# A change to a kernel

A Trainium2 kernel in raw Bass. Each change is traced through the code before it is run; then its result is given, and at the end why.

## The inputs

The reference program's inputs, by name, type and shape:

~~~text
L0_attn_x: float32 [4, 512, 256]
L0_attn_W_q: float32 [256, 256]
L0_attn_W_k: float32 [256, 256]
L0_attn_W_v: float32 [256, 256]
L0_attn_W_o: float32 [256, 256]
L0_ffn_Wr: float32 [256, 12]
L0_ffn_br: float32 [12]
L0_ffn_w1: float32 [12, 256, 640]
L0_ffn_b1: float32 [12, 640]
L0_ffn_w2: float32 [12, 640, 256]
L0_ffn_b2: float32 [12, 256]
L0_ffn_Wp1: float32 [256, 128]
L0_ffn_bp1: float32 [128]
L0_ffn_Wp2: float32 [128, 1]
L0_ffn_bp2: float32 [1]
L1_attn_kv_k: float32 [32, 128, 256]
L1_attn_kv_v: float32 [32, 128, 256]
L1_attn_Wq: float32 [256, 256]
L1_attn_Wo: float32 [256, 256]
L1_ffn_gate_w: float32 [8, 256]
L1_ffn_w_gate: float32 [8, 256, 176]
L1_ffn_w_up: float32 [8, 256, 176]
L1_ffn_w_down: float32 [8, 176, 256]
L1_ffn_shgate_w: float32 [256]
L1_ffn_shw_gate: float32 [256, 352]
L1_ffn_shw_up: float32 [256, 352]
L1_ffn_shw_down: float32 [352, 256]
~~~

## The kernel

This version passes the check below. Parts that the changes do not touch are left out, as marked.

~~~python
from contextlib import ExitStack
import concourse.bass as bass
from concourse import mybir
F32 = mybir.dt.float32
F32R = mybir.dt.float32r
BF16 = mybir.dt.bfloat16
U32 = mybir.dt.uint32
I32 = mybir.dt.int32
ACT = mybir.ActivationFunctionType
ALU = mybir.AluOpType
X = mybir.AxisListType.X
P = 128
D = 256
KD = D // P
NB = 4
S = 512
NT = NB * S // P
TB = S // P
# ... lines 19 to 22 left out
KEYS = 4096
NKT = KEYS // P
HG = 4
NG = HEADS // HG
PARTS = 3
SIDE = 6
ROWS = SIDE * DH + PARTS
# ... lines 30 to 37 left out
def build(nc, a, out):
    with ExitStack() as ctx:
# ... lines 40 to 42 left out
        def sem(name):
            return ctx.enter_context(nc.semaphore(name))
        ps = ctx.enter_context(nc.psum_tensor("banks", [P, 8, 512], F32))
# ... lines 46 to 48 left out
        ident = sb("ident", [P, P])
# ... lines 50 to 61 left out
        x_loaded = [sem(f"x_loaded{h}") for h in range(2)]
        setup_done, qkv_in, load_w = sem("setup_done"), sem("qkv_in"), sem("load_w")
        step = sem("vector_step")
        def sems(names):
            return [sem(n) for n in names.split()]
        def clear(*used):
            with nc.Block() as block:
                @block.gpsimd
                def _(pool):
                    for s in used[0::4]:
                        pool.sem_clear(s)
                @block.sync
                def _(sp):
                    for s in used[1::4]:
                        sp.sem_clear(s)
                @block.scalar
                def _(act):
                    for s in used[2::4]:
                        act.sem_clear(s)
                @block.vector
                def _(dve):
                    for s in used[3::4]:
                        dve.sem_clear(s)
        class Chain:
            def __init__(self, dve):
                self.dve, self.n = dve, 0
            def __call__(self, ins):
                ins.then_inc(step, 1)
                self.n += 1
            def wait(self):
                self.dve.wait_ge(step, self.n)
        def f32(t):
            return t.bitcast(F32)
        class Lane:
            def __init__(self, tag, bank, xn, xnT, stack):
# ... lines 97 to 101 left out
                self.stats_done, self.aggr_done, self.var_done, self.rstd_done, self.norm_done, self.turned, self.taken = self.norm_sems = (
                    [sem(n + tag) for n in ("ln_stats", "ln_aggr", "ln_var", "ln_rstd", "ln_norm", "ln_turned", "ln_taken")])
        def norm_stats(dve, n, rows, L):
            for t in range(TB):
                nc.vector.bn_stats(L.stats[:, t, :], rows(t)).then_inc(L.stats_done, 1)
            dve.wait_ge(L.stats_done, TB * (n + 1))
            for t in range(TB):
                nc.vector.bn_aggr(L.meanvar[:, t, :], L.stats[:, t, :]).then_inc(L.aggr_done, 1)
            dve.wait_ge(L.aggr_done, TB * (n + 1))
            nc.vector.tensor_scalar(L.vareps[:], L.meanvar[:, :, 1], EPS, None, ALU.add).then_inc(L.var_done, 1)
        def norm_apply(dve, n, rows, L):
            dve.wait_ge(L.rstd_done, n + 1)
            if n:
                dve.wait_ge(L.turned, n)
            for t in range(TB):
                nc.vector.tensor_scalar(L.xn[:, t, :], rows(t), L.meanvar[:, t, 0:1], L.rstd[:, t:t + 1],
                                        ALU.subtract, ALU.mult).then_inc(L.norm_done, 1)
        def norm_vector(dve, n, rows, L):
            norm_stats(dve, n, rows, L)
            norm_apply(dve, n, rows, L)
        def norm_pool(pool, n, L):
            pool.wait_ge(L.var_done, n + 1)
            nc.gpsimd.tensor_tensor(L.rstd[:], L.vareps[:], mhalf[:], ALU.pow).then_inc(L.rstd_done, 1)
        def norm_scalar(act, n, L):
            act.wait_ge(L.turned, n + 1)
            for k in range(KD):
                nc.scalar.copy(L.xnT[:, k, :], ps[:, L.bank + k, :]).then_inc(L.taken, 1)
        def turn_tile(pe, n, t, L):
            pe.wait_ge(L.norm_done, TB * n + t + 1)
            for k in range(KD):
                mm = nc.tensor.transpose(ps[:, L.bank + k, t * P:(t + 1) * P], L.xn[:, t, k * P:(k + 1) * P], ident[:])
            if t == TB - 1:
                mm.then_inc(L.turned, 1)
        def norm_tensor(pe, n, L):
            for t in range(TB):
                turn_tile(pe, n, t, L)
        main = Lane("", 0, xn, xnT, ctx)
# ... lines 139 to 171 left out
        with ExitStack() as l0:
# ... lines 173 to 189 left out
            def split_expert(eng, ops, i, done, before):
                ops.tensor_copy(w1h[i][:], w1f[:]).then_inc(done, 1)
                ops.tensor_copy(w2h[i][:], w2f[:]).then_inc(done, 1)
                eng.wait_ge(done, before + 2)
                ops.tensor_tensor(w1l[i][:], w1f[:], f32(w1h[i][:]), ALU.subtract).then_inc(done, 1)
                ops.tensor_tensor(w2l[i][:], w2f[:], f32(w2h[i][:]), ALU.subtract).then_inc(done, 1)
# ... lines 196 to 200 left out
            with nc.Block() as block:
                @block.sync
                def _(sp):
                    load_x(sp, 0)
                    for w, n in ((wq, "L0_attn_W_q"), (wk, "L0_attn_W_k"), (wv, "L0_attn_W_v")):
                        sp.dma_start(w[:], a[n].rearrange("(k p) e -> p k e", p=P)).then_inc(qkv_in, 16)
                    load_x(sp, 1)
                    for w, n in ((wo, "L0_attn_W_o"), (wr, "L0_ffn_Wr"), (wp1, "L0_ffn_Wp1"), (wqt, "wqT"), (wot, "woT")):
                        sp.dma_start(w[:], a[n].rearrange("(k p) e -> p k e", p=P)).then_inc(load_w, 16)
                    sp.dma_start(b1[:], a["b1T"]).then_inc(load_w, 16)
                    sp.dma_start(b2[:], a["L0_ffn_b2"]).then_inc(load_w, 16)
                    sp.dma_start(br[:], a["L0_ffn_br"].partition_broadcast(P)).then_inc(load_w, 16)
                    sp.dma_start(bp1[:], a["L0_ffn_bp1"].rearrange("(p o) -> p o", o=1)).then_inc(load_w, 16)
                    sp.dma_start(wp2[:], a["L0_ffn_Wp2"]).then_inc(load_w, 16)
                    sp.dma_start(bp2[:], a["L0_ffn_bp2"].partition_broadcast(P)).then_inc(load_w, 16)
                    load_expert(sp, 0, expert0_in)
                @block.gpsimd
                def _(pool):
                    nc.gpsimd.memset(ident[:], 0.0).then_inc(setup_done, 1)
                    pool.wait_ge(setup_done, 1)
                    nc.gpsimd.affine_select(out=ident[:], in_=ident[:], compare_op=ALU.not_equal, fill=1.0, base=0,
                                            pattern=[[-1, P]], channel_multiplier=1).then_inc(setup_done, 1)
                    nc.gpsimd.iota(iota_i[:], pattern=[[1, E0]], base=0, channel_multiplier=0).then_inc(setup_done, 1)
                @block.vector
                def _(dve):
                    nc.vector.memset(ones[:], 1.0)
                    dve.wait_ge(setup_done, 3)
                    nc.vector.tensor_copy(iota[:], iota_i[:])
                    nc.vector.memset(mhalf[:], -0.5)
            with ExitStack() as at:
                scale = float(D) ** -0.5
                class AttnLane(Lane):
                    def __init__(self, c):
# ... lines 234 to 242 left out
                        (self.q_mm, self.k_mm, self.v_mm, self.score_mm, self.pT_mm, self.pv_mm, self.proj_mm, self.route_mm,
                         self.q_taken, self.k_taken, self.v_taken, self.nmax_done, self.p_done, self.pT_act, self.pT_dve,
                         self.o_taken, self.rrec_done, self.x_done, self.xh_done) = self.attn_sems = sems(" ".join(n + tag for n in (
                             "q_mm k_mm v_mm score_mm pT_mm pv_mm proj_mm route_mm q_taken k_taken v_taken nmax_done "
                             "p_done pT_act pT_dve o_taken rrec_done x_done xh_done").split()))
                lanes = [AttnLane(c) for c in range(2)]
                assert NB % 2 == 0
                with nc.Fori(0, NB // 2) as b2i:
                    def rows_of(c):
                        return lambda t: x[:, bass.ds(2 * TB * b2i + TB * c + t, 1), :].rearrange("p o d -> p (o d)")
                    with nc.Block() as block:
                        @block.gpsimd
                        def _(pool):
                            for L in lanes:
                                norm_pool(pool, 0, L)
                            for L in lanes:
                                norm_pool(pool, 1, L)
                        @block.tensor
                        def _(pe):
# ... lines 262 to 267 left out
                            def qkv(L):
                                B = L.bank
                                pe.wait_ge(L.taken, KD)
# ... lines 271 to 273 left out
                                for i in range(TB):
                                    if i % 2 == 0:
                                        pe.wait_ge(L.q_taken, i // 2 + 1)
# ... lines 277 to 291 left out
                            def turn_probs(L):
                                pe.wait_ge(L.p_done, TB)
                                for kb in range(TB):
                                    for i in range(TB):
                                        mm = nc.tensor.transpose(ps[:, L.bank + kb, i * P:(i + 1) * P],
                                                                 L.pm[:, i, kb * P:(kb + 1) * P], ident[:])
# ... lines 298 to 315 left out
                            def router(L):
                                pe.wait_ge(L.taken, 2 * KD)
# ... lines 318 to 324 left out
                            norm_tensor(pe, 0, one)
                            norm_tensor(pe, 0, two)
# ... lines 327 to 338 left out
                            norm_tensor(pe, 1, one)
                            norm_tensor(pe, 1, two)
# ... lines 341 to 343 left out
                        def _(act):
                            for L in lanes:
                                norm_scalar(act, 0, L)
                            for L in lanes:
                                for m in range(KD):
                                    act.wait_ge(L.q_mm, m + 1)
                                    nc.scalar.activation(L.qT[:, m, :], ps[:, L.bank + 2 + m, :], ACT.Copy,
                                                         scale=scale).then_inc(L.q_taken, 1)
# ... lines 352 to 364 left out
                            for c, L in enumerate(lanes):
                                norm_scalar(act, 1, L)
# ... lines 367 to 369 left out
                        def _(dve):
                            dve.wait_ge(x_loaded[0], 16)
                            for c, L in enumerate(lanes):
                                norm_vector(dve, 0, rows_of(c), L)
# ... lines 374 to 390 left out
                            for c, L in enumerate(lanes):
                                rows = rows_of(c)
                                dve.wait_ge(L.rrec_done, 1)
                                for i in range(TB):
                                    dve.wait_ge(L.proj_mm, i // 2 + 1)
                                    nc.vector.scalar_tensor_tensor(out=rows(i), in0=ps[:, L.bank + 2 + i // 2, (i % 2) * D:(i % 2 + 1) * D],
                                                                   scalar=L.rrec[:, i:i + 1], in1=rows(i),
                                                                   op0=ALU.mult, op1=ALU.add).then_inc(L.x_done, 1)
                                dve.wait_ge(L.x_done, TB)
                                norm_vector(dve, 1, rows, L)
# ... lines 401 to 411 left out
                    clear(*[s for L in lanes for s in L.norm_sems + L.attn_sems])
            with ExitStack() as ex:
# ... lines 414 to 427 left out
                ksp = sb("ksp", [P, PARTS, KD, KC], BF16, ex)
                second_in, total_ready, chosen_ready, z_ready, ez_ready, count_mm, cw_done, cw_turned, cw_taken, bias_mm = sems(
                    "second_in total_ready chosen_ready z_ready ez_ready count_mm cw_done cw_turned cw_taken bias_mm")
                with nc.Block() as block:
                    @block.sync
                    def _(sp):
                        sp.wait_ge(first_split, 4)
                        load_expert(sp, 1, second_in)
                    @block.gpsimd
                    def _(pool):
                        pool.wait_ge(expert0_in, 32)
                        split_expert(pool, nc.gpsimd, 0, first_split, 0)
                    @block.tensor
                    def _(pe):
                        pe.wait_ge(total_ready, 1)
                        nc.tensor.matmul(ps[:, 0, 0:2 * E0], ones[:], total[:], start=True, stop=True).then_inc(count_mm, 1)
                        pe.wait_ge(cw_done, 1)
                        for t in range(NT):
                            mm = nc.tensor.transpose(ps[0:E0, 1 + t // 4, (t % 4) * P:(t % 4 + 1) * P], cw[:, t, :], ident[:])
                            if t % 4 == 3:
                                mm.then_inc(cw_turned, 1)
                        pe.wait_ge(cw_taken, 4)
                        for t in range(NT):
                            mm = nc.tensor.matmul(ps[:, t // 2, (t % 2) * D:(t % 2 + 1) * D], cwT[:, t * P:(t + 1) * P], b2[:],
                                                  start=True, stop=True)
                            if t % 2:
                                mm.then_inc(bias_mm, 1)
                    @block.vector
                    def _(dve):
                        ch = Chain(dve)
# ... lines 458 to 491 left out
                    def _(act):
                        act.wait_ge(z_ready, 1)
                        nc.scalar.activation(ez[:], z[:], ACT.Exp).then_inc(ez_ready, 1)
                        act.wait_ge(z_ready, 2)
                        nc.scalar.activation(etop[:], dtop[:], ACT.Exp).then_inc(ez_ready, 1)
                        for c in range(4):
                            act.wait_ge(cw_turned, c + 1)
                            nc.scalar.copy(cwT[:, c * S:(c + 1) * S], ps[0:E0, 1 + c, :]).then_inc(cw_taken, 1)
                        for j in range(1, NT // 2, 2):
                            act.wait_ge(bias_mm, j + 1)
                            nc.scalar.copy(acc[:, 2 * j:2 * j + 2, :], ps[:, j, :])
                clear(step)
# ... lines 504 to 511 left out
                def expert_pair(e0, more, k0):
                    with nc.Block() as block:
                        @block.sync
                        def _(sp):
# ... lines 516 to 520 left out
                            for n in range(times):
# ... lines 522 to 524 left out
                                for s in range(PARTS):
# ... lines 526 to 529 left out
                            sp.wait_ge(keys_out, 16 * PARTS * times)
# ... lines 531 to 535 left out
                        def _(pool):
                            pool.wait_ge(second_in, 32)
                            split_expert(pool, nc.gpsimd, 1, weights_split, 0)
                            for n in range(KPAIR if more else KEYS // KC - KPAIR * (E0 // 2 - 1)):
                                pool.wait_ge(keys_in, 16 * (n + 1))
                                if n:
                                    pool.wait_ge(keys_out, 16 * PARTS * n)
                                for s in range(PARTS):
                                    nc.gpsimd.tensor_copy(ksp[:, s], kf[:]).then_inc(key_parts, 1)
                                    if s < PARTS - 1:
# ... lines 546 to 586 left out
                        def _(act):
                            for n in range(NI * STEPS):
                                act.wait_ge(hidden_mm, n + 1)
                                if n >= 2:
                                    act.wait_ge(parts_done, n - 1)
                                bias = b1[:, bass.ds((e0 + n // (NI * NB)) * NI + n % NI, 1)]
                                nc.scalar.activation(hf[:, n % 2, :], ps[:, n % 4, :], ACT.Relu, bias=bias).then_inc(relu_done, 1)
# ... lines 594 to 627 left out
                    clear(*pair_sems)
# ... lines 629 to 635 left out
        gate_in = sem("gate_in")
# ... lines 637 to 642 left out
        def take_logits(ch, bank, taken):
            lg = ps[:, bank, 0:TB * 16].rearrange("p (i e) -> p i e", e=16)
            ch(nc.vector.tensor_copy(zs[:], lg[:, :, E1]))
            nc.vector.tensor_copy(z[:, 0:TB, 0:E1], lg[:, :, 0:E1]).then_inc(taken, 1)
# ... lines 647 to 665 left out
            ch(nc.vector.reciprocal(comb[:, :, E1], ezs[:]))
        with ExitStack() as l1:
            kst = [sb(f"kst{i}", [ROWS, HG, KEYS], BF16, l1) for i in range(2)]
            qst = [sb(f"qst{i}", [ROWS, HG, S], BF16, l1) for i in range(NB)]
            vnext = sb("vnext", [P, NKT, HG * DH], F32, l1)
            vcur = sb("vcur", [P, NKT, HG, VC], F32, l1)
            pring = sb("pring", [P, 2 * HG, S], F32, l1)
            osb = sb("osb", [P, S], F32, l1)
            orec = sb("orec", [P, TB, HG], F32, l1)
            maxp = sb("maxp", [P, HG, TB, KEYS // 512], F32, l1)
            mneg = sb("mneg", [P, HG * TB], F32, l1)
            mres = sb("mres", [HG * TB, P], F32, l1)
            mrow = sb("mrow", [HG * TB, PARTS, P], BF16, l1)
            q_loaded = [sem(f"q_loaded{i}") for i in range(NB)]
            v_loaded = sem("v_loaded")
# ... lines 681 to 687 stand in the diff
                    sp.dma_start(kst[i][s * DH:(s + 1) * DH], src).then_inc(done, 16)
            def load_values(sp, g):
                sp.dma_start(vnext[:], a["v"].rearrange("(t p) d -> p t d", p=P)[:, :, bass.ds(g * HG * DH, HG * DH)]
                             ).then_inc(v_loaded, 16)
            def load_queries(sp, i, g):
                for s in range(SIDE):
                    src = qparts[Q_PART[s]].rearrange("(h r) c -> r h c", r=DH)[:, bass.ds(g * HG, HG), i * S:(i + 1) * S]
                    sp.dma_start(qst[i][s * DH:(s + 1) * DH], src).then_inc(q_loaded[i], 16)
            def load_maxima(sp, i):
                for s in range(PARTS):
                    sp.dma_start(qst[i][SIDE * DH + s:SIDE * DH + s + 1].rearrange("o h s -> o (h s)"),
                                 mrow[:, s, :]).then_inc(rows_in, 16)
            NU = TB * (KEYS // 512) * (HG // 2)
            def max_unit(u, i, keys, base):
                qt, kb, hp = u // 16, (u % 16) // 2, u % 2
                for jj in range(2):
                    j = 2 * hp + jj
                    mm = nc.tensor.matmul(ps[:, base + jj, :], qst[i][0:SIDE * DH, j, qt * P:(qt + 1) * P],
                                          keys[0:SIDE * DH, j, kb * 512:(kb + 1) * 512], start=True, stop=True)
                return mm
# ... lines 708 to 710 left out
            def max_total():
                return nc.vector.tensor_reduce(mneg[:], maxp[:].rearrange("p h t k -> p (h t) k"), X, ALU.max, negate=True)
            with ExitStack() as qs:
                qf = sb("qf", [P, KD, S], F32, qs)
                qsp = sb("qsp", [P, PARTS, KD, S], BF16, qs)
                def residual(dve, b):
                    for t in range(TB * b, TB * b + TB):
                        nc.vector.scalar_tensor_tensor(out=x[:, t, :], in0=acc[:, t, :], scalar=fac[:, b:b + 1],
                                                       in1=x[:, t, :], op0=ALU.mult, op1=ALU.add).then_inc(x_done, 1)
                def half_queries(m):
                    for k in range(KD):
                        mm = nc.tensor.matmul(ps[:, 2 + m, :], wqt[:, k, m * P:(m + 1) * P], xnT[:, k, :],
                                              start=(k == 0), stop=(k == KD - 1))
                    mm.then_inc(q_mm, 1)
                def take_queries(act, n):
                    for m in range(KD):
                        if n:
# ... lines 728 to 736 stand in the diff
                            ops.tensor_copy(qsp[:, s, m], qf[:, m]).then_inc(q_split, 1)
                            if s < PARTS - 1:
# ... lines 739 to 768 stand in the diff
                    @block.tensor
                    def _(pe):
                        for m in range(KD):
                            for b in range(NB):
                                mm = nc.tensor.matmul(ps[:, 0, m * NB + b:m * NB + b + 1], xn[:, b, m * P:(m + 1) * P],
                                                      ones[:, 0:1], start=True, stop=True)
                        mm.then_inc(phi_mm, 1)
                        pe.wait_ge(step, 1)
                        for m in range(KD):
                            mm = nc.tensor.matmul(ps[:, 1, 0:NB], wp1[:, m, :], pooled[:, m * NB:(m + 1) * NB],
                                                  start=(m == 0), stop=(m == KD - 1))
# ... lines 780 to 795 stand in the diff
                        dve.wait_ge(phi_mm, 1)
                        ch(nc.vector.tensor_scalar(pooled[:], ps[:, 0, 0:KD * NB], 1.0 / S, None, ALU.mult))
                        dve.wait_ge(phi_mm, 2)
                        ch(nc.vector.tensor_scalar(hp[:], ps[:, 1, 0:NB], bp1[:, 0:1], 0.0, ALU.add, ALU.max))
                        ch.wait()
                        ch(nc.vector.tensor_scalar(gp[:], hp[:], wp2[:, 0:1], None, ALU.mult))
                        dve.wait_ge(phi_mm, 3)
                        ch(nc.vector.tensor_scalar(phi[:], ps[:, 2, 0:NB], bp2[:, 0:1], None, ALU.add))
                        dve.wait_ge(ephi_done, 1)
                        ch(nc.vector.tensor_scalar(ephi[:], ephi[:], 1.0, None, ALU.add))
                        ch.wait()
                        ch(nc.vector.reciprocal(phi[:], ephi[:]))
                        ch.wait()
                        ch(nc.vector.tensor_scalar(fac[:], phi[:], 0.7, -0.8, ALU.is_gt, ALU.mult))
# ... lines 810 to 877 stand in the diff
                        max_total().then_inc(max_done, 1)
                        dve.wait_ge(max_turned, 1)
                        src = ps[0:HG * TB, 0, 0:P]
                        for s in range(PARTS):
                            w = nc.vector.tensor_copy(mrow[:, s, :], src)
                            if s < PARTS - 1:
                                ch(w)
                                ch.wait()
                                ch(nc.vector.tensor_tensor(mres[:], src, mrow[:, s, :], ALU.subtract))
                                ch.wait()
                                src = mres[:]
                        w.then_inc(rows_ready, 1)
                clear(step, v_loaded, *q_loaded, *maxima_sems, *main.norm_sems)
            wgf, wuf = (sb(n, [P, KD, W1C], F32, l2, "right") for n in ("wgf", "wuf"))
# ... lines 892 to 896 left out
            def schedule(nexts):
                plan = [[] for _ in range(NB * NKT)]
                for i, nxt in enumerate(nexts):
                    end = (i + 1) * NKT - AHEAD
                    begin = i * NKT - (AHEAD if i else 0)
                    if nxt is not None:
                        for u in range(NU):
                            plan[begin + u * (end - begin) // NU].append(("max", nxt, u))
# ... lines 905 to 913 left out
            def run_scores(g, last):
# ... lines 915 to 918 left out
                with nc.Block() as block:
                    @block.sync
                    def _(sp):
# ... lines 922 to 934 left out
                        for i in range(NB):
                            if nexts[i] is not None:
                                sp.wait_ge(rows_ready, i + 1)
                                load_maxima(sp, nexts[i])
                                sp.wait_ge(rows_in, 16 * PARTS * (i + 1))
                            if not last and i < NB - 1:
                                sp.wait_ge(score_mm, NKT * HG * (i + 1))
# ... lines 942 to 944 left out
                        else:
                            for i in range(NB - 1):
                                sp.wait_ge(q_loaded[i], 16 * SIDE)
                            sp.wait_ge(stage_in, 16 * SIDE)
                            sp.wait_ge(v_loaded, 16)
                    @block.gpsimd
                    def _(pool):
                        for n in range(PIECES):
                            tiles = slice(n * NKT // PIECES, (n + 1) * NKT // PIECES)
                            nc.gpsimd.tensor_copy(vcur[:, tiles, :, 0:DH], vnext[:, tiles, :].rearrange("p t (h d) -> p t h d", h=HG)
                                                  ).then_inc(values_moved, 1)
                        if last:
                            norm_pool(pool, 0, main)
                    @block.tensor
                    def _(pe):
                        units = 0
                        def scores(i, kt, j):
                            n = (i * NKT + kt) * HG + j
# ... lines 963 to 966 left out
                            nc.tensor.matmul(ps[:, n % 3, :], kst[0][:, j, kt * P:(kt + 1) * P], qst[i][:, j, :],
                                             start=True, stop=True).then_inc(score_mm, 1)
                        def values(i, kt):
# ... lines 970 to 972 left out
                            pe.wait_ge(exp_done, HG * (G + 1))
                            if kt == 0 and i:
                                pe.wait_ge(sums_taken, i)
                            for j in range(HG):
                                mm = nc.tensor.matmul(ps[32 * j:32 * j + VC, 7, :], vcur[:, kt, j, :],
                                                      pring[:, (G % 2) * HG + j, :], start=(kt == 0), stop=(kt == NKT - 1))
                            mm.then_inc(value_mm, 1)
                        def front_products(pe, n, bank):
                            if n in (2, 4, 6):
                                pe.wait_ge(unit_taken, units)
                            if n in (0, 1):
                                for t in range(TB):
                                    mm = nc.tensor.transpose(ps[:, bank, t * P:(t + 1) * P], acc[:, t, n * P:(n + 1) * P], ident[:])
                            elif n in (2, 3):
# ... lines 987 to 990 left out
                            elif n in (4, 5):
                                pe.wait_ge(main.norm_done, TB)
                                for t in range(TB):
                                    mm = nc.tensor.transpose(ps[:, bank, t * P:(t + 1) * P], xn[:, t, (n - 4) * P:(n - 3) * P], ident[:])
# ... lines 995 to 999 left out
                        def unit(kind, i, u):
# ... lines 1001 to 1004 left out
                            if kind == "max":
                                if u == 0 and i == 0:
                                    pe.wait_ge(stage_in, 16 * SIDE)
                                    pe.wait_ge(q_loaded[0], 16 * SIDE)
                                if units < 16 and u % 2 == 0:
                                    pe.wait_ge(keys_moved, u // 2 * 512 // (KEYS // PIECES) + 1)
                                if u == 0 and i == NB - 1:
                                    pe.wait_ge(q_loaded[i], 16 * SIDE)
                                mm = max_unit(u, i, kst[1 if i == 0 else 0], base)
                            elif kind == "front":
                                mm = front_products(pe, u, base)
                            elif kind == "turn_max":
                                pe.wait_ge(max_done, nth(i))
                                mm = nc.tensor.transpose(ps[0:HG * TB, base, 0:P], mneg[:], ident[:])
                            else:
                                pe.wait_ge(sums_taken, i + 1)
                                for t in range(TB):
                                    mm = nc.tensor.transpose(ps[:, base, t * P:(t + 1) * P], osb[:, t * P:(t + 1) * P], ident[:])
                            mm.then_inc(unit_mm, 1)
                            units += 1
                        for i in range(NB):
                            if i:
                                pe.wait_ge(rows_in, 16 * PARTS * i)
                            for kt in range(NKT):
# ... lines 1029 to 1040 left out
                                elif i:
# ... lines 1042 to 1045 left out
                    def _(act):
                        for n in range(NB * NKT * HG):
                            G = n // HG
                            act.wait_ge(score_mm, n + 1)
                            if G >= 2 and n % HG == 0:
                                act.wait_ge(value_mm, G - 1)
                            nc.scalar.activation(pring[:, n % (2 * HG), :], ps[:, n % 3, :], ACT.Exp,
                                                 scale=float(DH) ** -0.5).then_inc(exp_done, 1)
                            if last and n == ((NB - 1) * NKT + EXPS) * HG:
                                route_exps(act)
                    @block.vector
                    def _(dve):
                        ch = Chain(dve)
                        units = 0
                        for n in range(PIECES):
                            cols = slice(n * KEYS // PIECES, (n + 1) * KEYS // PIECES)
                            nc.vector.tensor_copy(kst[0][:, :, cols], kst[1][:, :, cols]).then_inc(keys_moved, 1)
                        def unit(kind, i, u):
# ... lines 1064 to 1066 left out
                            if kind == "max":
                                max_reduce(u, base).then_inc(unit_taken, 1)
                                if u == NU - 1:
                                    dve.wait_ge(unit_taken, units + 1)
                                    max_total().then_inc(max_done, 1)
                            elif kind == "front":
                                front_results(u, base)
                            elif kind == "turn_max":
                                src = ps[0:HG * TB, base, 0:P]
                                if nth(i) > 1:
                                    dve.wait_ge(rows_in, 16 * PARTS * (nth(i) - 1))
                                for s in range(PARTS):
                                    part = nc.vector.tensor_copy(mrow[:, s, :], src)
                                    if s < PARTS - 1:
# ... lines 1081 to 1090 left out
                                part.then_inc(rows_ready, 1)
                            else:
                                view = ps[:, base, :].rearrange("p (t h c) -> p t h c", t=TB, h=HG)
                                ch(nc.vector.reciprocal(orec[:], view[:, :, :, DH]))
                                ch.wait()
                                dst = acc[:, TB * i:TB * (i + 1), bass.ds(g * HG * DH, HG * DH)].rearrange(
                                    "p t (h d) -> p t h d", h=HG)
                                for t in range(TB):
                                    w = nc.vector.tensor_tensor(dst[:, t], view[:, t, :, 0:DH],
                                                                orec[:, t, :].unsqueeze(2).to_broadcast([P, HG, DH]), ALU.mult)
                                w.then_inc(unit_taken, 1)
                            units += 1
                        def front_results(n, bank):
# ... lines 1104 to 1107 left out
                            elif n in (2, 3):
# ... lines 1109 to 1112 left out
                                if n == 3:
                                    dve.wait_ge(unit_taken, units + 1)
                                    norm_vector(dve, 0, rows, main)
# ... lines 1116 to 1137 left out
            with nc.Fori(0, NG - 1) as g:
                run_scores(g, False)
                clear(step, v_loaded, *q_loaded, *maxima_sems, *group_sems)
            aT = vnext[:].rearrange("p t c -> p (t c)")[:, 0:KD * S].rearrange("p (k s) -> p k s", k=KD)
            run_scores(NG - 1, True)
            clear(step, *route_sems, *main.norm_sems)
        with ExitStack() as l3:
            CR = PARTS * (E1 + 1)
# ... lines 1146 to 1150 left out
            cparts = sb("cparts", [P, TB, E1 + 1, PARTS], BF16, l3)
# ... lines 1152 to 1162 left out
            def trip(b, ffn, front, first, back):
# ... lines 1164 to 1167 left out
                with nc.Block() as block:
                    @block.sync
                    def _(sp):
                        outputs = ([b - 1] if back else []) + ([b] if ffn and not front else [])
                        for n, batch in enumerate(outputs):
                            sp.wait_ge(y_done, 2 * (n + 1))
                            sp.dma_start(out.rearrange("(t p) d -> p t d", p=P)[:, bass.ds(TB * batch, TB), :], yout[:]
                                         ).then_inc(stored, 16)
                            sp.wait_ge(stored, 16 * (n + 1))
                    @block.gpsimd
                    def _(pool):
                        if front and not first:
                            nc.gpsimd.tensor_copy(ab[:], acc[:, bass.ds(TB * nb, TB), :]).then_inc(ab_done, 1)
                            norm_pool(pool, 0, main)
                        if first:
# ... lines 1183 to 1185 left out
                            nc.gpsimd.affine_select(out=routed, in_=routed, compare_op=ALU.is_ge, fill=0.0, base=0,
                                                    pattern=[[-PARTS, E1], [0, H1]], channel_multiplier=1).then_inc(owner_set, 1)
                            nc.gpsimd.affine_select(out=owner[:, E1 * H1:W1C], in_=owner[:, E1 * H1:W1C], compare_op=ALU.is_ge,
                                                    fill=0.0, base=-PARTS * E1, pattern=[[0, HS1]],
                                                    channel_multiplier=1).then_inc(owner_set, 1)
                            pool.wait_ge(owner_set, 3)
                            nc.gpsimd.affine_select(out=routed, in_=routed, compare_op=ALU.is_ge, fill=0.0, base=PARTS - 1,
                                                    pattern=[[PARTS, E1], [0, H1]], channel_multiplier=-1).then_inc(owner_set, 1)
# ... lines 1194 to 1197 left out
                    def _(pe):
# ... lines 1199 to 1224 left out
                        def turn_back(m, bank):
                            for t in range(TB):
                                mm = nc.tensor.transpose(ps[:, bank, t * P:(t + 1) * P], yT[:, m, t * P:(t + 1) * P], ident[:])
                            mm.then_inc(y_mm, 1)
                        def front_step(n):
# ... lines 1230 to 1233 left out
                            elif n == 7:
# ... lines 1235 to 1237 left out
                            if n in (0, 1):
                                for t in range(TB):
                                    mm = nc.tensor.transpose(ps[:, 7, t * P:(t + 1) * P], ab[:, t, n * P:(n + 1) * P], ident[:])
                            elif n in (2, 3):
# ... lines 1242 to 1245 left out
                            elif n in (4, 5):
                                pe.wait_ge(main.norm_done, TB)
                                for t in range(TB):
                                    mm = nc.tensor.transpose(ps[:, 7, t * P:(t + 1) * P], xn[:, t, (n - 4) * P:(n - 3) * P], ident[:])
                            elif n == 6:
                                for t in range(TB):
                                    mm = router(7, t)
                            else:
                                for t in range(TB):
                                    mm = nc.tensor.transpose(ps[0:CR, 7, t * P:(t + 1) * P], cpartsf[:, t, :], ident[:])
# ... lines 1256 to 1420 left out
            clear(step, *trip_sems, *route_sems, *main.norm_sems)
# ... lines 1422 to 1428 left out
            clear(step, *trip_sems, *route_sems, *main.norm_sems)
            with nc.Fori(0, NB - 2) as b:
                trip(b + 1, True, True, False, True)
                clear(step, *trip_sems, *route_sems, *main.norm_sems)
# ... lines 1433 to 1462 left out
~~~

## The check

Each version is built for the chip and then run in the instruction-level simulator with its race detector on. The run must end, and the outputs must be finite and agree with the reference within bounds. A version can fail by a data race, a semaphore race, a deadlock, NaN or inf, wrong values, a read of memory that it has not written, or a refusal by the build. The simulator fills memory that was never written with NaN and refuses most reads of bytes that still belong to an earlier tile.

## Change 1, to the kernel above

~~~diff
--- before.py
+++ after.py
@@ -681,7 +681,6 @@
             keys_in0, ones_set, max_mm, max_taken, max_turned = sems("keys_in0 ones_set max_mm max_taken max_turned")
             rows_in, max_done, rows_ready = maxima_sems = sems("rows_in max_done rows_ready")
             q_mm, q_taken, q_split, q_left, q_stored, x_done = query_sems = sems("q_mm q_taken q_split q_left q_stored x_done")
-            first_stored = sem("first_stored")
             def load_keys(sp, i, g, done):
                 for s in range(SIDE):
                     src = kparts[K_PART[s]].rearrange("(h r) c -> r h c", r=DH)[:, bass.ds(g * HG, HG), :]
@@ -728,9 +727,9 @@
                             act.wait_ge(q_split, PARTS * (KD * (n - 1) + m + 1))
                         act.wait_ge(q_mm, KD * n + m + 1)
                         nc.scalar.copy(qf[:, m, :], ps[:, 2 + m, :]).then_inc(q_taken, 1)
-                def split_queries(eng, ops, n, after_first=True):
-                    if after_first:
-                        eng.wait_ge(*((q_stored, 32 * n) if n else (first_stored, 16)))
+                def split_queries(eng, ops, n):
+                    if n:
+                        eng.wait_ge(q_stored, 16 * KD * n)
                     for m in range(KD):
                         eng.wait_ge(q_taken, KD * n + m + 1)
                         for s in range(PARTS):
@@ -739,30 +738,43 @@
                                 eng.wait_ge(q_split, PARTS * (KD * n + m) + s + 1)
                                 ops.tensor_tensor(qf[:, m], qf[:, m], qsp[:, s, m], ALU.subtract).then_inc(q_left, 1)
                                 eng.wait_ge(q_left, (PARTS - 1) * (KD * n + m) + s + 1)
-                def store_queries(sp, n, b):
+                def store_queries(sp, b):
                     for m in range(KD):
-                        sp.wait_ge(q_split, PARTS * (KD * n + m + 1))
+                        sp.wait_ge(q_split, PARTS * (KD * b + m + 1))
                         sp.dma_start(qparts[:, m * P:(m + 1) * P, b * S:(b + 1) * S].rearrange("s p c -> p s c"),
-                                     qsp[:, :, m, :]).then_inc(first_stored if m and b == 0 else q_stored, 16)
+                                     qsp[:, :, m, :]).then_inc(q_stored, 16)
                         if m == 0:
-                            sp.wait_ge(q_stored, 32 * n + 16)
+                            sp.wait_ge(q_stored, 16 * (KD * b + 1))
                             if b < NB - 1:
                                 load_queries(sp, b, 0)
                 pooled = sb("pooled", [P, KD * NB], F32, qs)
                 hp, gp, ephi, phi = (sb(n, [P, NB], F32, qs) for n in ("hp", "gp", "ephi", "phi"))
                 phi_mm, ephi_done = sems("phi_mm ephi_done")
+                STATS = {4: 2, 30: 3}
+                APPLY = {6: 2, 32: 3}
+                PIECE = {u0 + (i if i < TB else 5 + 2 * (i - TB)): (n, i) for u0, n in ((8, 2), (34, 3)) for i in range(TB + KD)}
                 with nc.Block() as block:
                     @block.sync
                     def _(sp):
                         load_keys(sp, 1, 0, keys_in0)
-                        store_queries(sp, 0, 0)
+                        store_queries(sp, 0)
                         load_values(sp, 0)
-                        sp.wait_ge(q_loaded[0], 16 * SIDE)
-                        sp.wait_ge(keys_in0, 16 * SIDE)
+                        for b in range(1, NB):
+                            store_queries(sp, b)
+                        sp.wait_ge(q_stored, 16 * KD * NB)
+                        sp.wait_ge(rows_ready, 1)
+                        load_maxima(sp, 0)
+                        sp.wait_ge(rows_in, 16 * PARTS)
+                        for b in range(1, NB - 1):
+                            sp.wait_ge(q_loaded[b], 16 * SIDE)
+                        sp.wait_ge(v_loaded, 16)
                     @block.gpsimd
                     def _(pool):
                         norm_pool(pool, 0, main)
-                        pool.wait_ge(main.rstd_done, 1)
+                        for b in range(1, NB):
+                            norm_pool(pool, b, main)
+                            split_queries(pool, nc.gpsimd, b)
+                        pool.wait_ge(q_split, PARTS * KD * NB)
                         nc.gpsimd.memset(kst[1][SIDE * DH:ROWS], 1.0).then_inc(ones_set, 1)
                         pool.wait_ge(ones_set, 1)
                         nc.gpsimd.memset(vcur[:, :, :, DH], 1.0)
@@ -780,16 +792,38 @@
                         mm.then_inc(phi_mm, 1)
                         pe.wait_ge(step, 3)
                         nc.tensor.matmul(ps[:, 2, 0:NB], ones[:], gp[:], start=True, stop=True).then_inc(phi_mm, 1)
-                        norm_tensor(pe, 0, main)
-                        pe.wait_ge(main.taken, KD)
-                        half_queries(0)
-                        half_queries(1)
+                        for b in range(2):
+                            norm_tensor(pe, b, main)
+                            pe.wait_ge(main.taken, KD * (b + 1))
+                            if b:
+                                pe.wait_ge(q_taken, KD * b)
+                            half_queries(0)
+                            half_queries(1)
+                        pe.wait_ge(keys_in0, 16 * SIDE)
+                        pe.wait_ge(q_loaded[0], 16 * SIDE)
+                        for u in range(NU):
+                            if u in PIECE:
+                                b, i = PIECE[u]
+                                if i < TB:
+                                    turn_tile(pe, b, i, main)
+                                elif i == TB:
+                                    pe.wait_ge(main.taken, KD * (b + 1))
+                                    pe.wait_ge(q_taken, KD * b)
+                                    half_queries(0)
+                                else:
+                                    half_queries(1)
+                            if u >= 2:
+                                pe.wait_ge(max_taken, u - 1)
+                            max_unit(u, 0, kst[1], 4 + 2 * (u % 2)).then_inc(max_mm, 1)
+                        pe.wait_ge(max_done, 1)
+                        nc.tensor.transpose(ps[0:HG * TB, 0, 0:P], mneg[:], ident[:]).then_inc(max_turned, 1)
                     @block.scalar
                     def _(act):
                         act.wait_ge(step, 4)
                         nc.scalar.activation(ephi[:], phi[:], ACT.Exp, scale=-1.0).then_inc(ephi_done, 1)
-                        norm_scalar(act, 0, main)
-                        take_queries(act, 0)
+                        for b in range(NB):
+                            norm_scalar(act, b, main)
+                            take_queries(act, b)
                     @block.vector
                     def _(dve):
                         ch = Chain(dve)
@@ -810,68 +844,22 @@
                         ch.wait()
                         ch(nc.vector.tensor_scalar(fac[:], fac[:], 1.0, None, ALU.add))
                         ch.wait()
-                        residual(dve, 0)
-                        dve.wait_ge(x_done, TB)
-                        norm_vector(dve, 0, lambda t: x[:, t, :], main)
-                        split_queries(dve, nc.vector, 0, False)
-                clear(step, *query_sems, *main.norm_sems)
-                STATS = {1 + 20 * n: n for n in range(NB - 1)}
-                APPLY = {3 + 20 * n: n for n in range(NB - 1)}
-                PIECE = {5 + 20 * n + (i if i < TB else 5 + 2 * (i - TB)): (n, i) for n in range(NB - 1) for i in range(TB + KD)}
-                with nc.Block() as block:
-                    @block.sync
-                    def _(sp):
-                        sp.wait_ge(first_stored, 16)
-                        for n in range(NB - 1):
-                            store_queries(sp, n, n + 1)
-                        sp.wait_ge(q_stored, 32 * (NB - 1))
-                        sp.wait_ge(rows_ready, 1)
-                        load_maxima(sp, 0)
-                        sp.wait_ge(rows_in, 16 * PARTS)
-                        for n in range(1, NB - 1):
-                            sp.wait_ge(q_loaded[n], 16 * SIDE)
-                        sp.wait_ge(v_loaded, 16)
-                    @block.gpsimd
-                    def _(pool):
-                        for n in range(NB - 1):
-                            norm_pool(pool, n, main)
-                            split_queries(pool, nc.gpsimd, n)
-                    @block.tensor
-                    def _(pe):
-                        for u in range(NU):
-                            if u in PIECE:
-                                n, i = PIECE[u]
-                                if i < TB:
-                                    turn_tile(pe, n, i, main)
-                                elif i == TB:
-                                    pe.wait_ge(main.taken, KD * (n + 1))
-                                    if n:
-                                        pe.wait_ge(q_taken, KD * n)
-                                    half_queries(0)
-                                else:
-                                    half_queries(1)
-                            if u >= 2:
-                                pe.wait_ge(max_taken, u - 1)
-                            max_unit(u, 0, kst[1], 4 + 2 * (u % 2)).then_inc(max_mm, 1)
-                        pe.wait_ge(max_done, 1)
-                        nc.tensor.transpose(ps[0:HG * TB, 0, 0:P], mneg[:], ident[:]).then_inc(max_turned, 1)
-                    @block.scalar
-                    def _(act):
-                        for n in range(NB - 1):
-                            norm_scalar(act, n, main)
-                            take_queries(act, n)
-                    @block.vector
-                    def _(dve):
-                        ch = Chain(dve)
+                        def stats_of(b):
+                            residual(dve, b)
+                            dve.wait_ge(x_done, TB * (b + 1))
+                            norm_stats(dve, b, lambda t: x[:, TB * b + t, :], main)
+                        def apply_of(b):
+                            norm_apply(dve, b, lambda t: x[:, TB * b + t, :], main)
+                        stats_of(0)
+                        apply_of(0)
+                        stats_of(1)
+                        split_queries(dve, nc.vector, 0)
+                        apply_of(1)
                         for u in range(NU):
                             if u in STATS:
-                                n = STATS[u]
-                                residual(dve, n + 1)
-                                dve.wait_ge(x_done, TB * (n + 1))
-                                norm_stats(dve, n, lambda t: x[:, TB * (n + 1) + t, :], main)
+                                stats_of(STATS[u])
                             if u in APPLY:
-                                n = APPLY[u]
-                                norm_apply(dve, n, lambda t: x[:, TB * (n + 1) + t, :], main)
+                                apply_of(APPLY[u])
                             dve.wait_ge(max_mm, u + 1)
                             max_reduce(u, 4 + 2 * (u % 2)).then_inc(max_taken, 1)
                         dve.wait_ge(max_taken, NU)
~~~

### Trace

1. The diff by hunk.
 - `first_stored` is removed; `query_sems` keeps its names.
 - `split_queries` loses `after_first`; for n > 0 it waits `q_stored` ≥ 16·KD·n.
 - `store_queries(sp, b)` counts by batch, and every store increments `q_stored`.
 - STATS, APPLY and PIECE are restated for batches 2 and 3 only, and two Blocks become one.
 - sync: keys, store 0, values, stores 1..3, then the `mrow` load and the tail waits.
 - gpsimd: norm and split for 1..3, then memsets of `kst[1]` rows and `vcur`.
 - tensor: batches 0 and 1 ahead of the units, 2 and 3 inside them, banks 0-3 for norm and queries, 4-7 for units.
 - vector: residual, stats, apply, split 0, then the unit loop.
 - The middle `clear(step, *query_sems, *main.norm_sems)` goes. The clear after this Block is `clear(step, v_loaded, *q_loaded, *maxima_sems, *main.norm_sems)`.

2. Semaphores never cleared now: `query_sems`. They are created in l1 and the block runs once, outside any Fori. The old code also left their second-round values in place. Their only printed users are in this block. Does `x_done` clash with the attention one? That is `self.x_done` of a lane, so no.

3. Counting the norm semaphores over four rounds. `norm_stats(n)` waits `stats_done` ≥ 4(n+1) and `aggr_done` ≥ 4(n+1); one producer, the Vector engine, in order n = 0,1,2,3. `norm_pool(n)` waits `var_done` ≥ n+1 and gives `rstd_done` n+1. `norm_apply(n)` waits `rstd_done` ≥ n+1 and `turned` ≥ n. `turn_tile(n,t)` waits `norm_done` ≥ 4n+t+1. `norm_scalar(n)` waits `turned` ≥ n+1 and gives `taken` 2(n+1). All agree with KD = 2.

4. Can stats(b+1) overwrite `meanvar` while apply(b) reads it? Vector order is `stats_of(0)`, `apply_of(0)`, `stats_of(1)`. `stats_of(1)` writes `L.stats`, waits, and writes `meanvar` after apply(0) on the same engine. The `stats_done` ≥ 8 wait sits between, but it does not name apply(0)'s completion. The old loop had stats(n+1) after apply(n) too, though there `max_mm` units with turn-tile results intervened. In the new order, four `scalar_tensor_tensor` residuals, the `x_done` wait, four `bn_stats` and a `stats_done` wait come between. `x_done` ≥ 8 is fulfilled by Vector instructions issued after apply(0). The queue is strict FIFO, and the write-after-read is on one in-order engine; a later instruction of it completing means the earlier reads have been made. `vareps(1)` is written after pool's rstd(0) read: `rstd_done` ≥ 1 was waited for in apply(0). `rstd` written for n=1 by pool: it follows `var_done` ≥ 2, which the Vector engine posts after apply(0) read `rstd`, on the same FIFO.

5. Batch 0 and 1 on the tensor engine. `norm_tensor(0)` writes banks 0,1. Before it, phi used `ps[:,0]`, `ps[:,1]`, `ps[:,2]`; the Vector engine's reads precede `fac`, which precedes residual and `norm_done`. Phi reads `xn[:, b, ...]` on PE, then apply(0) overwrites `xn`: the Vector engine had waited `phi_mm` ≥ 3, later. The `phi` exp is also done. half_queries write banks 2,3 after `taken` ≥ 2.
 For b = 1, `norm_tensor(1)` writes banks 0,1 after `norm_done` ≥ 5..8, with `taken` ≥ 2 waited earlier, so ACT has drained 0,1. `half_queries` for b=1 reads `xnT` after `taken` ≥ 4 and writes 2,3 after `q_taken` ≥ 2. ACT writes `xnT` for 1 while PE may be reading it for half_queries(0)? `norm_scalar(1)` waits `turned` ≥ 2, which follows half_queries 0 on PE, matmuls completing in order. This closes.

6. ACT: `take_queries(act, n)` waits `q_split` ≥ 3(2(n-1)+m+1), then `q_mm` ≥ 2n+m+1, and writes `qf[:, m]`. For n=1, m=0: `q_split` ≥ 3; m=1: 6. `q_split` for batch 0 comes from the Vector engine, batch 1 from Pool, serially? Pool's split(1) first waits `q_stored` ≥ 32, which needs both stores of batch 0, and the last of those waited `q_split` ≥ 6. So increments of the two engines do not mix. For `qsp` that same wait covers reuse. `q_left` of batch 0 ends at 4, all before `q_split` 6, since each tensor_copy waits for `q_left`. Closed.

7. Is `q_stored` ambiguous? `store_queries(b)` m=0: waits `q_stored` ≥ 16(2b+1). For b=1: 48. Before it, batch 0's m=1 store was issued and not waited for by SP directly; but `q_split` ≥ 9 came from Pool after `q_stored` ≥ 32, so all of batch 0 has landed. Then 48 means m=0 of batch 1. For b=0: the m=0 store is the only one in flight at the wait of 16, as m=1 is issued later. The m=1 store then increments to 32 with nothing after until Pool saw 32. `load_queries(b,0)` then reads `qparts` rows 0..127 at g=0: HG·DH columns from row 0. DH is unprinted; with D = 256 and the m=0 half passing in the old code, the bounds are unchanged. Batch 3 is skipped by `b < NB - 1`.

8. Deadlock walk. Pool: `norm_pool(0)`, `norm_pool(1)` waits `var_done` 2, from `stats_of(1)`, which precedes `split_queries(0)` on the Vector engine. Vector: split 0 waits `q_taken` 1, 2, from ACT after `q_mm`, from PE after `norm_tensor(0)`. PE then enters `norm_tensor(1)`, waiting `norm_done` 5, from `apply_of(1)` after split 0; `apply_of(1)` waits `rstd_done` 2 and `turned` 1. No cycle. Then PE waits `taken` 4, `q_taken` 2, `keys_in0`, and `q_loaded[0]` 16·6, loaded by SP after `q_stored` 16. SP had `load_values` next with no wait before `store_queries(1)`. Fine.

9. Unit loop. At u=4 Vector runs `stats_of(2)`, needing nothing of PE; at u=6 `apply_of(2)`: `rstd_done` 3 comes from Pool `norm_pool(2)`, after `split_queries(1)`, which needs `q_stored` 32 and `q_taken` 3,4. ACT `take_queries(1)` needs `q_mm` 4, issued by PE before units. `turned` 2 likewise. PE at u=8 waits `norm_done` 9; Vector reaches it after units 4 and 5, which PE has issued. u=8..11 turn tiles, u=8+5=13 half 0, u=15 half 1. PE at 13 waits `taken` 6, `q_taken` 4. No wait on later units. Batch 3: stats 30, apply 32, pieces 34-37, 39, 41. `norm_pool(3)` after Pool split(2): `q_stored` 64, `q_taken` 5,6 from u=13,15. NU = 4·8·2 = 64, so all fit.
 Keys of PIECE: i=4 → u0+5, i=5 → u0+7; consistent with `elif i == TB`.

10. Does `half_queries(1)` for batch 2 at u=15 lack a `q_taken` guard for bank 3? `q_taken` ≥ 4 at u=13 covers both banks of batch 1. Banks 4-7 serve units only: base 4 or 6, two banks each, reuse guarded by `max_taken` ≥ u-1. Final transpose writes bank 0 after `max_done`; ACT's bank-0 reads of batch 3 ended before `taken` 8, waited at u=39.

11. The memsets. `kst[1][SIDE*DH:ROWS]` and `vcur[:, :, :, DH]` formerly followed `q_loaded`-related SP waits only by block; now max units read `keys[0:SIDE * DH]`, disjoint rows of `kst[1]`. Load keys writes the same lower rows. Does the memset's start partition 6·DH fall in order? It is unchanged. `vcur` columns are unread in this block. But the new `pool.wait_ge(q_split, 24)`: its last increments are Pool's own, 3·2·4 = 24. Met.

12. End of block: SP waits `q_stored` 128, `rows_ready` 1, `mrow` load into `qst[0]` rows from SIDE·DH; `rows_in` 48; `q_loaded[1..2]`, `v_loaded` 16. `keys_in0` and `q_loaded[0]` are waited for by PE. Could `load_maxima(0)` overlap a read of `qst[0]`? max_unit reads rows below SIDE·DH and `rows_ready` follows `max_done`. `q_loaded[3]` is unused here. The clear follows the Block's end with all increments waited for.

13. `step`: the phi chain and the `mrow` chain now share one Chain, `ch`, in one Block with no clear between. In the old code a fresh `Chain(dve)` started at 0 after `clear(step,...)`; the diff removes both the clear and the second Chain, so n goes on from the phi count. Later `ch.wait()` in the `mrow` part uses that running n. PE waits of `step` 1, 3, and ACT's 4 are by then past.
 Are those unambiguous? pooled = 1, hp = 2, gp = 3, phi = 4, each next step awaiting `phi_mm` or `ch.wait`. Unchanged code.

14. `residual(dve, 0)` follows `ch.wait()` on `fac`. `x[:, t]` for batch b is read by `norm_apply(b)` later, after `x_done` ≥ 4(b+1). `xn` overwritten by apply(1): waits `turned` 1, so all PE transposes of batch 0 are done. `split_queries(0)` on Vector interleaves with Pool's nothing; `qf` read, `qsp` written, first use.

15. Weighing. The riskiest new accesses are `qf`/`qsp` passing from Vector (batch 0) to Pool (batch 1), closed by `eng.wait_ge(q_stored, 16 * KD * n)`, and `meanvar` in step 4, closed by engine order and the `x_done` wait. Lines 884 on and `max_reduce` are partly unprinted. The forecast is that the version passes.

Verdict before the run: it passes the check (chance of passing: 85 in 100).

### Result

The version passed the check.

## Why change 1 passed

A near version failed with a data race:

~~~text
RaceCondition: Serialization hazard (Pool instruction with Q7 core 6 writing SBUF partitions 96-111 then Pool instruction with Q7 core 0 writing SBUF partitions 96-111): the earlier instruction is Pool instruction #178 and engine Pool is only synchronized with Pool instructions through #177 when the current instruction issues; two Q7 cores both reading, or both writing, the same 16 SBUF partitions at the same time can corrupt data and hang the Pool engine (seen on trn2 hardware). Make the Pool engine wait for the earlier instruction's completion before it issues the current one.
Earlier instruction:
[cut]
~~~

From that version to this one:

~~~diff
--- before.py
+++ after.py
@@ -775,4 +775,5 @@
                             norm_pool(pool, b, main)
                             split_queries(pool, nc.gpsimd, b)
+                        pool.wait_ge(q_split, PARTS * KD * NB)
                         nc.gpsimd.memset(kst[1][SIDE * DH:ROWS], 1.0).then_inc(ones_set, 1)
                         pool.wait_ge(ones_set, 1)
~~~

The deciding place is on Pool, where batch 3's split is followed by `nc.gpsimd.memset(kst[1][SIDE * DH:ROWS], 1.0)`. The last split instruction, `ops.tensor_copy(qsp[:, s, m], qf[:, m])` with s = 2 and m = 1, has no wait after it inside `split_queries`, because `if s < PARTS - 1:` skips it. It covers all partitions from 0, so core 6 writes 96-111. The memset starts at `SIDE * DH`, so its core 0 writes there.

`pool.wait_ge(q_split, PARTS * KD * NB)`, which is 3·2·4 = 24, holds the memset until that copy completes.

The near version differs only by this line. Its message names core 6, then core 0, both writing 96-111, with Pool synchronized only through #177 while #178 is open. The pair is the last copy and this memset, which the added line parts.

The rule that two Q7 cores must not write the same 16 partitions at once comes from the message. The Trainium skill's GPSIMD page supports the basis: consecutive Pool instructions are no barrier between cores. In the old kernel `pool.wait_ge(main.rstd_done, 1)` covered the only preceding Pool instruction there, the `pow`. That wait was removed by the change.

On a chip. No chip run of this version is shown, and a pass in the simulator leaves that open.

The trace in hindsight. The forecast was right, but the trace missed the decisive hazard. Step 11 touched the line and closed it only as satisfiable ("Met"), without asking which cores write which partitions.

Step 11, "formerly followed `q_loaded`-related SP waits only by block": false. The memset followed `pool.wait_ge(main.rstd_done, 1)` on Pool itself, in the same Block as those SP waits.

Step 7, "reads `qparts` rows 0..127": false. It reads HG·DH rows, and since `ROWS` = 6·DH + 3 must fit 128 partitions, DH is at most 20 and the rows at most 80.

Step 14, "interleaves with Pool's nothing": false. `stats_of(1)` posts `var_done` 2 before `split_queries(0)`, so Pool's `pow` for batch 1 can run beside that split; it touches neither `qf` nor `qsp`.

Step 1 omitted the removed `rstd_done` wait. The pass settles the semaphore counts and the deadlock walk for the simulator. Step 15 noted that `max_reduce` is partly unprinted.

To carry over. When Pool work is put ahead of a Pool write that starts at another partition, check that Pool waits for the last preceding instruction's completion, counting Q7 cores from each operand's start partition.
